# A change to a kernel

A Trainium2 kernel in Tile for eight cores. Each change is traced through the code before it is run; then its result is given, and at the end why.

## The reference

~~~python
import numpy as np
import jax
import jax.numpy as jnp
def _softmax(x, axis=-1):
    return jax.nn.softmax(x, axis=axis)
def _gelu(x):
    return jax.nn.gelu(x, approximate=True)
def _silu(x):
    return jax.nn.silu(x)
def _sigmoid(x):
    return jax.nn.sigmoid(x)
def _layernorm(x, axis=-1, eps=1e-05):
    m = jnp.mean(x, axis=axis, keepdims=True)
    v = jnp.var(x, axis=axis, keepdims=True)
    return (x - m) / jnp.sqrt(v + eps)
def _scatter_add(tgt, idx, src, axis=0):
    return tgt.at[idx].add(src)
def _segment_sum(src, seg, n):
    return jax.ops.segment_sum(src, seg, n)
kernel_name = 'mk_flamingo_gated_d1_seqx_r8_f744bf'
def setup_float32(seed: int=0):
    np.random.seed(seed)
    _w = jnp.asarray
    def _rec_inputs():
        import jax
        import jax.numpy as jnp
        _rk = jax.random.key(0)
        x = 7.22e-05 + 1 * jax.random.normal(jax.random.fold_in(_rk, 1), (32, 128, 128), jnp.float32)
        _lenS = 128 - jax.random.randint(jax.random.fold_in(_rk, 7), (32,), 0, max(1, 128 // 4) + 1, jnp.int32)
        _lenS2 = 128 - jax.random.randint(jax.random.fold_in(_rk, 8), (32,), 0, max(1, 128 // 4) + 1, jnp.int32)
        _ctx_1024P = jax.random.normal(jax.random.fold_in(_rk, 11), (32, 16, 128), jnp.float32)
        _ctx_1024c = jax.random.dirichlet(jax.random.fold_in(_rk, 511), 0.3 * jnp.ones((16,), jnp.float32), (32, 128))
        _ctx_1024t = jnp.einsum('bsk,bkd->bsd', _ctx_1024c, _ctx_1024P)
        _ctx_1024t = _ctx_1024t * jax.lax.rsqrt(jnp.mean(jnp.square(_ctx_1024t)) + 1e-12) * 0.953939
        ctx_1024 = 4.13588e-05 + 0.999923 * (_ctx_1024t + 0.3 * jax.random.normal(jax.random.fold_in(_rk, 611), (32, 128, 128), jnp.float32))
        _g = jax.random.normal(jax.random.fold_in(_rk, 9001), (2, 1), jnp.float32)
        _g = jnp.sign(_g) * jnp.maximum(jnp.abs(_g), 1.0) + (_g == 0) * 1.0
        g_xattn = _g[0]
        g_ffn = _g[1]
        return (x, ctx_1024, g_xattn, g_ffn)
    x, ctx_1024, g_xattn, g_ffn = _rec_inputs()
    def _L0_xattn_setup():
        import jax, jax.numpy as jnp
        import numpy as np
        D_MODEL = 128
        H = 16
        D_K = D_MODEL // H
        key = jax.random.key(0)
        ks = jax.random.split(key, 8)
        B, S = (4, 256)
        q = jax.random.normal(ks[0], (B, S, D_MODEL), dtype=jnp.float32)
        k = jax.random.normal(ks[1], (B, S, D_MODEL), dtype=jnp.float32)
        v = jax.random.normal(ks[2], (B, S, D_MODEL), dtype=jnp.float32)
        scale = 1.0 / np.sqrt(D_MODEL)
        W_q = jax.random.normal(ks[3], (H, D_MODEL, D_K), dtype=jnp.float32) * scale
        W_k = jax.random.normal(ks[4], (H, D_MODEL, D_K), dtype=jnp.float32) * scale
        W_v = jax.random.normal(ks[5], (H, D_MODEL, D_K), dtype=jnp.float32) * scale
        W_o = jax.random.normal(ks[6], (D_MODEL, H * D_K), dtype=jnp.float32) * scale
        b_o = jax.random.normal(ks[7], (D_MODEL,), dtype=jnp.float32) * 0.01
        return {'q': q, 'k': k, 'v': v, 'W_q': W_q, 'W_k': W_k, 'W_v': W_v, 'W_o': W_o, 'b_o': b_o}
    _L0_xattn_all = _L0_xattn_setup()
    _L0_xattn_in = {k: v for k, v in _L0_xattn_all.items() if k in ('W_q', 'W_k', 'W_v', 'W_o', 'b_o')}
    del _L0_xattn_all
    def _L0_ffn_setup():
        import jax, jax.numpy as jnp
        import numpy as np
        EMB = 128
        FF = 4 * EMB
        def _ternary(w):
            scale = jnp.maximum(jnp.mean(jnp.abs(w)), 1e-08)
            w_t = jnp.clip(jnp.round(w / scale), -1.0, 1.0)
            return w + jax.lax.stop_gradient(w_t - w)
        key = jax.random.key(0)
        kx, k1, k2, kb1, kb2 = jax.random.split(key, 5)
        x = jax.random.normal(kx, (4, 256, EMB), dtype=jnp.float32)
        lim1 = 1.0 / np.sqrt(EMB)
        lim2 = 1.0 / np.sqrt(FF)
        W1 = jax.random.uniform(k1, (FF, EMB), jnp.float32, -lim1, lim1)
        b1 = jax.random.uniform(kb1, (FF,), jnp.float32, -lim1, lim1)
        W2 = jax.random.uniform(k2, (EMB, FF), jnp.float32, -lim2, lim2)
        b2 = jax.random.uniform(kb2, (EMB,), jnp.float32, -lim2, lim2)
        return {'x': x, 'W1': W1, 'b1': b1, 'W2': W2, 'b2': b2}
    _L0_ffn_all = _L0_ffn_setup()
    _L0_ffn_in = {k: v for k, v in _L0_ffn_all.items() if k in ('W1', 'b1', 'W2', 'b2')}
    del _L0_ffn_all
    return {'x': x, 'ctx_1024': ctx_1024, 'g_xattn': g_xattn, 'g_ffn': g_ffn, 'L0_xattn_W_q': _L0_xattn_in['W_q'], 'L0_xattn_W_k': _L0_xattn_in['W_k'], 'L0_xattn_W_v': _L0_xattn_in['W_v'], 'L0_xattn_W_o': _L0_xattn_in['W_o'], 'L0_xattn_b_o': _L0_xattn_in['b_o'], 'L0_ffn_W1': _L0_ffn_in['W1'], 'L0_ffn_b1': _L0_ffn_in['b1'], 'L0_ffn_W2': _L0_ffn_in['W2'], 'L0_ffn_b2': _L0_ffn_in['b2']}
def reference_float32(x, ctx_1024, g_xattn, g_ffn, L0_xattn_W_q, L0_xattn_W_k, L0_xattn_W_v, L0_xattn_W_o, L0_xattn_b_o, L0_ffn_W1, L0_ffn_b1, L0_ffn_W2, L0_ffn_b2):
    import jax
    import jax.numpy as jnp
    def _L0_xattn_ref(q, k, v, W_q, W_k, W_v, W_o, b_o):
        import jax, jax.numpy as jnp
        import numpy as np
        D_MODEL = 128
        H = 16
        D_K = D_MODEL // H
        qh = jnp.einsum('bsd,hdk->hbsk', q, W_q)
        kh = jnp.einsum('bsd,hdk->hbsk', k, W_k)
        vh = jnp.einsum('bsd,hdk->hbsk', v, W_v)
        scores = jnp.einsum('hbsk,hbtk->hbst', qh, kh) / jnp.sqrt(jnp.asarray(D_K, qh.dtype))
        attn = jax.nn.softmax(scores, axis=-1)
        out = jnp.einsum('hbst,hbtk->hbsk', attn, vh)
        out = jnp.transpose(out, (1, 2, 0, 3)).reshape(q.shape[0], q.shape[1], H * D_K)
        return out @ W_o.T + b_o
    def _L0_ffn_ref(x, W1, b1, W2, b2):
        import jax, jax.numpy as jnp
        import numpy as np
        EMB = 128
        FF = 4 * EMB
        def _ternary(w):
            scale = jnp.maximum(jnp.mean(jnp.abs(w)), 1e-08)
            w_t = jnp.clip(jnp.round(w / scale), -1.0, 1.0)
            return w + jax.lax.stop_gradient(w_t - w)
        h = jnp.einsum('bsd,fd->bsf', x, _ternary(W1)) + b1
        h = jax.nn.gelu(h, approximate=False)
        out = jnp.einsum('bsf,df->bsd', h, _ternary(W2)) + b2
        return out
    x = x + jnp.tanh(g_xattn[0]) * _L0_xattn_ref(_layernorm(x, axis=-1), ctx_1024, ctx_1024, L0_xattn_W_q, L0_xattn_W_k, L0_xattn_W_v, L0_xattn_W_o, L0_xattn_b_o)
    x = x + jnp.tanh(g_ffn[0]) * _L0_ffn_ref(_layernorm(x, axis=-1), L0_ffn_W1, L0_ffn_b1, L0_ffn_W2, L0_ffn_b2)
    return x
_drawn_inputs = setup_float32
def setup_float32(seed=0):
    import zlib
    import numpy as np
    out = dict(_drawn_inputs(seed))
    spreads = {}
    factors = {'L0_xattn_b_o': 7.742, 'L0_ffn_b1': 8.0, 'L0_ffn_b2': 200.0}
    for name, (base, spread) in spreads.items():
        noise = np.random.default_rng([zlib.crc32(name.encode()), seed]).standard_normal(out[name].shape)
        drawn = base * np.exp(spread * noise) if base else spread * noise
        out[name] = jnp.asarray(drawn.astype(out[name].dtype))
    for name, factor in factors.items():
        out[name] = (out[name] * factor).astype(out[name].dtype)
    return out
def setup_inputs():
    return {k: jnp.asarray(v).astype(jnp.bfloat16) for k, v in setup_float32(0).items()}
def reference(**inputs):
    out = reference_float32(**{k: v.astype(jnp.float32) for k, v in inputs.items()})
    return jax.tree.map(lambda v: v.astype(jnp.bfloat16), out)
~~~

## The kernel

This version passes the check below.

~~~python
import contextlib
import concourse.bass as bass
import concourse.tile as tile
from concourse import mybir
from concourse.libnrt import get_dma_mask_from_physical, logical_to_physical_core_id
BF16 = mybir.dt.bfloat16
F32 = mybir.dt.float32
ACT = mybir.ActivationFunctionType
ALU = mybir.AluOpType
AX = mybir.AxisListType
NB = 4
S = 128
D = 128
H = 16
DK = 8
EPS = 1e-5
SCALE = 1.0 / 8.0**0.5
ORDER = """
    mf nident bn0 m4 sel4 aggr0 eps0 ctr rstd0 wtr ccopy qapply0 bn1 1 qtr0 wcopy bn2 aggr1 aggr2
    wsum0 eps1 3 kmm0 bn3 kmm1 rstd1 qcopy0 aggr3 vmm kcopy0 eps2 qmm0 qmm0b tanh qapply1 rstd2
    qmaska qmask0 qmaskb vcopy wsum1 qapply3 14 scores0 kcopy1 qtr1 wthrmm1 exp0 qapply2 qcopy1
    wthr1 qmm1 scores1 bog qmask1 w2negb obase0 qtr2 exp1 pv0 qcopy2 scores2 w2posb qmm2 wotr exp2
    scores3 woprep qmask2 w2nega pv1 exp3 recip0 scores4 w2posa norm0 qmask3 pv2 exp4 pv3 scores5
    recip1 norm1 otr0 wthrmm0 exp5 ocopy0 scores6 wthr0 w1pos omm0 otr1 pv4 w1neg keep0 pv5 exp6
    ocopy1 scores7 lbn0 recip2 laggr0 norm2 obase1 leps0 omm1 exp7 otr2 pv6 lrstd0 ocopy2 obase2
    recip3a omm2 norm3a lbn2 table pv7 lbn1 wback0 laggr2 recip3b leps2 norm3 lrstd2 laggr1 obase3
    leps1 lapply0 otr3 wback1 wout0 lrstd1 lapply2 ltr0 ocopy3 fb0 lapply1 wout1 ltr2 omm3 lcopy0
    fb1 lbn3 keep1 f10 keep2 lcopy2 laggr3 ltr1 keep3 fb2 leps3 gelu0 lcopy1 fb3 lrstd3 f11 f20
    lapply3 gelu1 f12 fin0 ltr3 gelu2 lcopy3 f21 f13 fin1 f22 gelu3 fin2 f23 fin3
"""
def input_shard_spec():
    eight = ("core_a", "core_b", "hbm")
    return {"x": (eight, None, None), "ctx_1024": (eight, None, None)}
def kernel(tc: tile.TileContext, ins: dict, outs: list) -> None:
    nc = tc.nc
    x, ctx = ins["x"], ins["ctx_1024"]
    out = outs[0]
    Pool = mybir.EngineType.Pool
    SP = mybir.EngineType.SP
    PE, DVE, ACTE = mybir.EngineType.PE, mybir.EngineType.DVE, mybir.EngineType.Activation
    with (
        tc.sbuf_pool(name="const", bufs=1) as const,
        tc.sbuf_pool(name="work", bufs=2) as work,
        tc.psum_pool(name="ps_m", bufs=2) as ps_m,
        tc.psum_pool(name="ps_1", bufs=1) as ps_1,
        contextlib.ExitStack() as stack,
        tc.manual_schedule(engines={PE, DVE, ACTE, Pool, SP}),
    ):
        pools = {"s": stack.enter_context(tc.psum_pool(name="ps_s", bufs=2))}
        ps_s = pools["s"]
        def late_bank(shape, name):
            if "t" not in pools:
                stack.close()
                pools["t"] = stack.enter_context(tc.psum_pool(name="ps_t", bufs=4))
            return pools["t"].tile(shape, F32, name=name, tag="t")
        def bank(shape, dt, name):
            return ps_m.tile(shape, dt, name=name, tag="m")
        xr = const.tile([S, NB, D], BF16, name="xr")
        cr = const.tile([128, 4, D], BF16, name="cr")
        wqkv = const.tile([128, D * DK], BF16, name="wqkv")
        w3 = [ins[f"L0_xattn_W_{n}"].rearrange("h d k -> h (d k)") for n in "qkv"]
        gt = const.tile([128, 2], BF16, name="gt")
        w1n = const.tile([128, 4, D], BF16, name="w1n")
        w2n = const.tile([128, 512], BF16, name="w2n")
        won = const.tile([128, 128], BF16, name="won")
        bo = const.tile([1, 128], BF16, name="bo")
        bias = const.tile([128, 3, 128], BF16, name="bias")
        ones = const.tile([128, 128], BF16, name="ones")
        nc.vector.memset(ones[:], 1.0)
        warm = const.tile([128, 1], F32, name="warm")
        nc.vector.memset(warm[:], 0.0)
        nc.scalar.activation(warm[:], warm[:], ACT.Exp)
        nhalf = const.tile([128, NB], F32, name="nhalf")
        nc.vector.memset(nhalf[:], -0.5)
        onesf = const.tile([128, 128], F32, name="onesf")
        nc.vector.memset(onesf[:], 1.0)
        nc.vector.memset(wqkv[32:64, :], 0.0)
        nc.vector.memset(wqkv[64:128, :], 0.0)
        nc.vector.memset(bias[:], 0.0)
        nc.gpsimd.dma_start(out=cr[:], in_=ctx.rearrange("b (q i) d -> (b q) i d", i=4))
        nc.sync.dma_start(out=xr[:, 0, :], in_=x[0])
        nc.sync.dma_start(out=wqkv[0:16, :], in_=w3[0])
        nc.sync.dma_start(out=wqkv[16:32, :], in_=w3[1])
        nc.sync.dma_start(out=wqkv[32:48, :], in_=w3[2])
        nc.sync.dma_start(out=xr[:, 1:NB, :], in_=x[1:NB].rearrange("b s d -> s b d"))
        nc.sync.dma_start(out=w1n[:], in_=ins["L0_ffn_W1"].rearrange("(c p) d -> p c d", p=128))
        nc.sync.dma_start(out=w2n[:], in_=ins["L0_ffn_W2"][:, :])
        nc.sync.dma_start(out=won[:], in_=ins["L0_xattn_W_o"][:, :])
        nc.sync.dma_start(out=gt[:, 0:1], in_=ins["g_xattn"][:].partition_broadcast(128))
        nc.sync.dma_start(out=gt[:, 1:2], in_=ins["g_ffn"][:].partition_broadcast(128))
        nc.sync.dma_start(out=bo[:], in_=ins["L0_xattn_b_o"][:].unsqueeze(0))
        nc.sync.dma_start(out=bias[0:4, 0, :], in_=ins["L0_ffn_b1"][:].rearrange("(c p) -> c p", c=4))
        nc.sync.dma_start(out=bias[0:1, 1, :], in_=ins["L0_ffn_b2"][:].unsqueeze(0))
        ident = const.tile([128, 128], BF16, name="ident")
        nc.gpsimd.affine_select(
            out=ident[:], in_=ones[:], compare_op=ALU.is_equal, fill=0.0,
            base=0, pattern=[[-1, 128]], channel_multiplier=1,
        )
        mk = const.tile([128, 4, 4], BF16, name="mk")
        nc.gpsimd.affine_select(
            out=mk[:], in_=ones[:, 0:16].rearrange("p (j g) -> p j g", j=4), compare_op=ALU.is_ge, fill=0.0,
            base=0, pattern=[[-8, 4], [-32, 4]], channel_multiplier=1,
        )
        nc.gpsimd.affine_select(
            out=mk[:], in_=mk[:], compare_op=ALU.is_ge, fill=0.0,
            base=7, pattern=[[8, 4], [32, 4]], channel_multiplier=-1,
        )
        mf = const.tile([128, 4], F32, name="mf")
        m4 = const.tile([128, 4, S], BF16, name="m4")
        sel4 = const.tile([128, 4, 128], BF16, name="sel4")
        vau = const.tile([128, NB, H, DK + 1], BF16, name="vau")
        spare = ps_s.tile([128, 2, 512], F32, name="spare", tag="s")
        def spin(n):
            for _ in range(n):
                nc.tensor.matmul(spare[:, 0, 0:128], ones[:], ones[:], start=True, stop=True)
        st1 = const.tile([128, NB, 6], F32, name="st1")
        mv1 = const.tile([128, NB, 2], F32, name="mv1")
        rs1 = const.tile([128, NB], F32, name="rs1")
        xn = const.tile([128, NB, D], BF16, name="xn")
        qbd = [const.tile([128, 4, S], BF16, name=f"qbd{b}") for b in range(NB)]
        def bn(st, src, b):
            nc.vector.bn_stats(st[:, b, :], src[:, b, :])
        def aggr(st, mv, b):
            nc.vector.bn_aggr(mv[:, b, :], st[:, b, :])
        def eps(mv, lo, hi):
            nc.vector.tensor_scalar(out=mv[:, lo:hi, 1], in0=mv[:, lo:hi, 1], scalar1=EPS, scalar2=None, op0=ALU.add)
        def rstd(rs, mv, lo, hi):
            nc.gpsimd.tensor_tensor(out=rs[:, lo:hi], in0=mv[:, lo:hi, 1], in1=nhalf[:, lo:hi], op=ALU.pow)
        def ln_apply(dst, src, b, mv, rs, eng=None):
            (eng or nc.vector).tensor_scalar(
                out=dst, in0=src, scalar1=mv[:, b, 0:1], scalar2=rs[:, b : b + 1],
                op0=ALU.subtract, op1=ALU.mult,
            )
        def tr(src, name):
            p = bank([128, 128], BF16, name)
            nc.tensor.transpose(p[:], src, ident[:])
            return p
        pairs = {0: (0,), 1: (1,), 2: (2, 3)}
        xnT = [const.tile([128, len(p), S], BF16, name=f"xnT{b}") for b, p in pairs.items()]
        qs = {}
        def q_apply(b, eng=None):
            ln_apply(xn[:, b, :], xr[:, b, :], b, mv1, rs1, eng)
        def q_tr(b):
            qs[b] = bank([128, len(pairs[b]), S], BF16, "pxt")
            for i, bb in enumerate(pairs[b]):
                nc.tensor.transpose(qs[b][:, i, :], xn[:, bb, :], ident[:])
        def q_copy(b):
            nc.vector.tensor_copy(xnT[b][:], qs[b][:])
        def q_mm(b):
            qs[b] = bank([128, len(pairs[b]), S], F32, "pq")
            nc.tensor.matmul(qs[b][:], wt[0], xnT[b][:], start=True, stop=True)
        def q_mask(b, lo=0, hi=4):
            q, i = (qs[2], b - 2) if b > 1 else (qs[b], 0)
            nc.vector.tensor_tensor(
                out=qbd[b][:, lo:hi], in0=q[:, i].unsqueeze(1).to_broadcast([128, hi - lo, S]), in1=m4[:, lo:hi],
                op=ALU.mult,
            )
        wt3 = const.tile([128, 3, H, DK], BF16, name="wt3")
        wt = [wt3[:, i].rearrange("d h k -> d (h k)") for i in range(3)]
        def chunk_mask():
            nc.vector.tensor_copy(m4[:], mf[:].unsqueeze(2).to_broadcast([128, 4, S]))
        pT = const.tile([128, NB, H, S], BF16, name="pT")
        x1 = const.tile([128, NB, D], F32, name="x1")
        rec = const.tile([128, NB, H], F32, name="rec")
        units = {}
        def scores(u):
            b, gg = divmod(u, 2)
            ps = ps_s.tile([128, 2, 4, S], F32, name="ps", tag="s")
            units[u] = ps
            if u:
                nc.tensor.matmul(ps[:, 0, 0:2], ones[:], m4[:, 0:2], start=True, stop=True)
            for i in range(2):
                g = 2 * gg + i
                nc.tensor.matmul(
                    ps[:, i], kT[32 * g : 32 * g + 32, b, :], qbd[b][32 * g : 32 * g + 32, :, :], start=True, stop=True
                )
        def expu(u):
            b, gg = divmod(u, 2)
            nc.scalar.activation(
                pT[:, b, 8 * gg : 8 * gg + 8, :], units.pop(u)[:].rearrange("t i j s -> t (i j) s"), ACT.Exp, scale=SCALE
            )
        def pv_unit(u):
            b, gg = divmod(u, 2)
            for h in range(8 * gg, 8 * gg + 8):
                nc.tensor.matmul(po[:, b % 2, h, :], pT[:, b, h, :], vau[:, b, h, :], start=True, stop=True)
        os_ = [const.tile([128, H, DK], BF16, name=f"o{b}") for b in range(NB)]
        def recip(b, lo=0, hi=H):
            nc.vector.reciprocal(rec[:, b, lo:hi], po[:, b % 2, lo:hi, DK])
        def norm(b, lo=0, hi=H):
            nc.vector.tensor_tensor(
                out=os_[b][:, lo:hi, :], in0=po[:, b % 2, lo:hi, 0:DK],
                in1=rec[:, b, lo:hi].unsqueeze(2).to_broadcast([128, hi - lo, DK]), op=ALU.mult,
            )
        oT = [const.tile([128, 128], BF16, name=f"oT{b}") for b in range(NB)]
        ot = {}
        def o_base(b):
            nc.tensor.matmul(x1p[b], ident[:], xr[:, b, :], start=True, stop=False)
            nc.tensor.matmul(x1p[b], ones[:], bias[:, 2, :], start=False, stop=False)
        def o_tr(b):
            ot[b] = tr(os_[b][:].rearrange("s h k -> s (h k)"), "pot")
        def o_copy(b):
            nc.vector.tensor_copy(oT[b][:], ot[b][:])
        def o_mm(b):
            nc.tensor.matmul(x1p[b], oT[b][:], woT[:], start=False, stop=True)
        st2 = const.tile([128, NB, 6], F32, name="st2")
        mv2 = const.tile([128, NB, 2], F32, name="mv2")
        rs2 = const.tile([128, NB], F32, name="rs2")
        mine = [const.tile([128, D], BF16, name=f"mine{b}") for b in range(NB)]
        xT2 = [const.tile([128, S], BF16, name=f"xT2{b}") for b in range(NB)]
        hid = {}
        xn2 = [const.tile([128, D], BF16, name=f"xn2{b}") for b in range(NB)]
        f1t = {}
        def l_apply(b):
            ln_apply(xn2[b][:], x1p[b], b, mv2, rs2)
        def l_tr(b):
            f1t[b] = tr(xn2[b][:], "pxt2")
        def l_copy(b):
            nc.vector.tensor_copy(xT2[b][:], f1t[b][:])
        def keep(b):
            nc.scalar.copy(x1[:, b, :], x1p[b])
        def fb(b):
            hid[b] = late_bank([128, 4, S], "ph")[:]
            nc.tensor.matmul(hid[b], bias[:, 0, :], sel4[:], start=True, stop=False)
        def f1(b):
            for c in range(4):
                nc.tensor.matmul(hid[b][:, c, :], w1T[:, c, :], xT2[b][:], start=False, stop=c == 3)
        def gelu(b):
            hT = const.tile([128, 4, S], BF16, name=f"hT{b}")
            nc.scalar.activation(hT[:], hid[b], ACT.Gelu)
            hid[b] = hT
        def f2(b):
            pf = bank([128, D], F32, "pf")
            nc.tensor.matmul(pf[:], ones[:], bias[:, 1, :], start=True, stop=False)
            for c in range(4):
                nc.tensor.matmul(pf[:], hid[b][:, c, :], w2T[:, c, :], start=False, stop=c == 3)
            hid[b] = pf
        def fin(b):
            nc.vector.scalar_tensor_tensor(
                out=mine[b][:], in0=hid[b][:], scalar=tg[:, 1:2], in1=x1[:, b, :], op0=ALU.mult, op1=ALU.add
            )
        wn = [w1n[:].rearrange("p c d -> p (c d)"), w2n[:]]
        rsum = const.tile([128, 2], F32, name="rsum")
        wabs = const.tile([128, 512], BF16, name="wabs")
        th = const.tile([128, 2], F32, name="th")
        nth = const.tile([128, 2], F32, name="nth")
        wT = [const.tile([128, 4, 128], BF16, name=f"wT{i}") for i in range(2)]
        w1T, w2T = wT
        pos = [const.tile([128, 512], BF16, name=f"pos{i}") for i in range(2)]
        neg = [const.tile([128, 512], BF16, name=f"neg{i}") for i in range(2)]
        nident = const.tile([128, 128], BF16, name="nident")
        def w_sum(i):
            nc.scalar.activation(wabs[:], wn[i], ACT.Abs, accum_out=rsum[:, i : i + 1])
        def w_thr_mm(i):
            qs["t"] = bank([128, 1], F32, "pth")
            nc.tensor.matmul(qs["t"][:], onesf[:], rsum[:, i : i + 1], start=True, stop=True)
        def w_thr(i):
            c = slice(i, i + 1)
            nc.vector.tensor_scalar(
                out=th[:, c], in0=qs["t"][:], scalar1=0.5 / 65536.0, scalar2=0.5e-8, op0=ALU.mult, op1=ALU.max
            )
            nc.vector.tensor_scalar(out=nth[:, c], in0=th[:, c], scalar1=-1.0, scalar2=None, op0=ALU.mult)
        def w_pos(i, eng, lo=0, hi=512):
            eng.tensor_scalar(out=pos[i][:, lo:hi], in0=wn[i][:, lo:hi], scalar1=th[:, i : i + 1], scalar2=None, op0=ALU.is_gt)
        def w_neg(i, eng, lo=0, hi=512):
            eng.tensor_scalar(out=neg[i][:, lo:hi], in0=wn[i][:, lo:hi], scalar1=nth[:, i : i + 1], scalar2=None, op0=ALU.is_lt)
        tg = const.tile([128, 2], F32, name="tg")
        woT = const.tile([128, 128], BF16, name="woT")
        def wo_tr():
            qs["o"] = tr(won[:], "pwo")
        def wo_prep():
            nc.vector.tensor_scalar(out=woT[:], in0=qs["o"][:], scalar1=tg[:, 0:1], scalar2=None, op0=ALU.mult)
        def bog():
            nc.vector.tensor_scalar(out=bias[0:1, 2, :], in0=bo[:], scalar1=tg[0:1, 0:1], scalar2=None, op0=ALU.mult)
        V, G = nc.vector, nc.gpsimd
        cxT = const.tile([128, NB, 4, 32], BF16, name="cxT")
        cxf = cxT[:].rearrange("d b i q -> d (b i q)")
        kT = const.tile([128, NB, S], BF16, name="kT")
        pbank = ps_1.tile([128, 512], F32, name="po", tag="po")
        po = pbank[:, 0 : 2 * H * (DK + 1)].rearrange("p (a h k) -> p a h k", a=2, h=H)
        xbank = ps_1.tile([128, NB, D], F32, name="x1p", tag="x1")
        x1p = [xbank[:, 0], xbank[:, 1], xbank[:, 2], pbank[:, 320:448]]
        hold = {}
        def bn2(b):
            nc.vector.bn_stats(st2[:, b, :], x1p[b])
        def wtr():
            hold["wt"] = pbank[:, 0:192].bitcast(BF16).rearrange("p (k w) -> p k w", w=48)
            v = wqkv[:].rearrange("w (d k) -> w k d", k=DK)
            for k in range(DK):
                nc.tensor.transpose(hold["wt"][:, k, :], v[:, k, :], ident[:, 0:48])
        def wcopy():
            nc.scalar.copy(wt3[:], hold.pop("wt").rearrange("d k (w h) -> d w h k", w=3))
        def ctr():
            hold["c"] = xbank[:].rearrange("p b d -> p (b d)")[:, 0:256].bitcast(BF16).rearrange("p (i c) -> p i c", i=4)
            for i in range(4):
                nc.tensor.transpose(hold["c"][:, i, :], cr[:, i, :], ident[:])
        def ccopy():
            nc.scalar.copy(cxT[:], hold.pop("c").rearrange("d i (b q) -> d b i q", q=32))
        def kmm(part):
            if part == 0:
                nc.tensor.matmul(xbank[:, 0], wt[1], cxf[:, 0:S], start=True, stop=True)
            else:
                hold["k"] = ps_s.tile([128, NB - 1, S], F32, name="pk", tag="s")
                nc.tensor.matmul(hold["k"][:], wt[1], cxf[:, S:], start=True, stop=True)
        def kcopy(part):
            if part == 0:
                nc.scalar.copy(kT[:, 0], xbank[:, 0])
            else:
                nc.vector.tensor_copy(kT[:, 1:NB], hold["k"][:])
        def qmm0b():
            nc.tensor.matmul(pbank[:, 320:448], wt[0], xnT[0][:, 0], start=True, stop=True)
        def qmask0b(j):
            nc.scalar.mul(qbd[0][:, j, :], pbank[:, 320:448], mf[:, j : j + 1])
        def vmm():
            hold["v"] = bank([128, NB, H, DK], F32, "pv")
            for b in range(NB):
                nc.tensor.matmul(
                    hold["v"][:, b].rearrange("t h k -> t (h k)"), cxf[:, S * b : S * b + S], wt[2], start=True, stop=True
                )
        def vcopy():
            nc.vector.tensor_copy(vau[:, :, :, 0:DK], hold["v"][:])
        def do_sel4():
            nc.gpsimd.affine_select(
                out=sel4[:], in_=ones[:].unsqueeze(1).to_broadcast([128, 4, 128]), compare_op=ALU.is_equal, fill=0.0,
                base=0, pattern=[[-1, 4], [0, 128]], channel_multiplier=1,
            )
        def w_back(i):
            hold["w", i] = late_bank([128, 4, 128], "pwt")
            for c in range(4):
                cs = slice(c * 128, c * 128 + 128)
                nc.tensor.matmul(hold["w", i][:, c, :], pos[i][:, cs], ident[:], start=True, stop=False)
                nc.tensor.matmul(hold["w", i][:, c, :], neg[i][:, cs], nident[:], start=False, stop=True)
        steps = {
            "mf": lambda: nc.vector.tensor_reduce(mf[:], mk[:], AX.X, ALU.add),
            "m4": chunk_mask,
            "ctr": ctr, "ccopy": ccopy, "vmm": vmm, "vcopy": vcopy, "sel4": do_sel4, "bog": bog,
            "nident": lambda: nc.gpsimd.tensor_scalar(out=nident[:], in0=ident[:], scalar1=-1.0, scalar2=None, op0=ALU.mult),
            "tanh": lambda: nc.scalar.activation(tg[:], gt[:], ACT.Tanh),
            "wotr": wo_tr, "woprep": wo_prep,
            "w1pos": lambda: w_pos(0, V), "w1neg": lambda: w_neg(0, V),
            "w2posa": lambda: w_pos(1, G, 0, 256), "w2posb": lambda: w_pos(1, G, 256, 512),
            "w2nega": lambda: w_neg(1, G, 0, 256), "w2negb": lambda: w_neg(1, G, 256, 512),
            "recip3a": lambda: recip(3, 0, 8), "norm3a": lambda: norm(3, 0, 8),
            "recip3b": lambda: recip(3, 8, H),
            "table": lambda: nc.scalar.activation(warm[:], warm[:], ACT.Gelu),
            "qmaska": lambda: qmask0b(2), "qmaskb": lambda: qmask0b(3), "qmm0b": qmm0b, "wtr": wtr, "wcopy": wcopy,
        }
        for i in range(2):
            steps |= {
                f"kmm{i}": lambda i=i: kmm(i), f"kcopy{i}": lambda i=i: kcopy(i),
                f"wsum{i}": lambda i=i: w_sum(i), f"wthrmm{i}": lambda i=i: w_thr_mm(i), f"wthr{i}": lambda i=i: w_thr(i),
                f"wback{i}": lambda i=i: w_back(i),
                f"wout{i}": lambda i=i: nc.scalar.copy(wT[i][:], hold["w", i][:]),
            }
        for lo, hi in ((0, 1), (1, 2), (2, 4)):
            steps[f"eps{lo}"] = lambda lo=lo, hi=hi: eps(mv1, lo, hi)
            steps[f"rstd{lo}"] = lambda lo=lo, hi=hi: rstd(rs1, mv1, lo, hi)
        for b in range(NB):
            steps |= {
                f"bn{b}": lambda b=b: bn(st1, xr, b), f"aggr{b}": lambda b=b: aggr(st1, mv1, b),
                f"qapply{b}": lambda b=b: q_apply(b, V if b < 2 else G),
                f"qtr{b}": lambda b=b: q_tr(b), f"qcopy{b}": lambda b=b: q_copy(b), f"qmm{b}": lambda b=b: q_mm(b),
                f"qmask{b}": lambda b=b: q_mask(b, 0, 2 if b == 0 else 4),
                f"recip{b}": lambda b=b: recip(b), f"norm{b}": lambda b=b: norm(b, 8 if b == 3 else 0, H),
                f"otr{b}": lambda b=b: o_tr(b), f"ocopy{b}": lambda b=b: o_copy(b),
                f"obase{b}": lambda b=b: o_base(b), f"omm{b}": lambda b=b: o_mm(b),
                f"lbn{b}": lambda b=b: bn2(b), f"laggr{b}": lambda b=b: aggr(st2, mv2, b),
                f"leps{b}": lambda b=b: eps(mv2, b, b + 1), f"lrstd{b}": lambda b=b: rstd(rs2, mv2, b, b + 1),
                f"lapply{b}": lambda b=b: l_apply(b), f"ltr{b}": lambda b=b: l_tr(b), f"lcopy{b}": lambda b=b: l_copy(b),
                f"keep{b}": lambda b=b: keep(b), f"fb{b}": lambda b=b: fb(b), f"f1{b}": lambda b=b: f1(b),
                f"gelu{b}": lambda b=b: gelu(b), f"f2{b}": lambda b=b: f2(b), f"fin{b}": lambda b=b: fin(b),
            }
        for u in range(2 * NB):
            steps |= {
                f"scores{u}": lambda u=u: scores(u), f"exp{u}": lambda u=u: expu(u), f"pv{u}": lambda u=u: pv_unit(u),
            }
        nc.gpsimd.memset(vau[:, :, :, DK : DK + 1], 1.0)
        spin(20)
        for name in ORDER.split():
            if name.isdigit():
                spin(int(name))
            else:
                steps[name]()
        gat = [nc.dram_tensor(f"gat{b}", [8, S, D], BF16) for b in range(NB)]
        ov = out.rearrange("(r b) s d -> b r (s d)", b=NB)
        with tc.collective(
            replica_groups=[list(range(8))], shared_outs=[e[:] for e in gat], sems=NB
        ) as cc:
            for arm in tc.SwitchCoreId([Pool, SP], n=128):
                phys = int(arm) % 128
                rank = arm.logical % 8
                base = arm.logical - rank
                p_of = [logical_to_physical_core_id(base + r, arm.node_id_4) for r in range(8)]
                if rank == 0:
                    cc.wait_entry_barrier(synchronizes=[gat[NB - 1][:]])
                    for b in range(NB):
                        nc.sync.dma_start(out=out[b], in_=mine[b][:])
                        cc.wait_inc(
                            cc.sems[b],
                            sum(get_dma_mask_from_physical(p_of[r], phys).bit_count() for r in range(1, 8)),
                            acquire=[gat[b][:]],
                        )
                        nc.sync.dma_start(out=ov[b, 1:8], in_=gat[b][1:8].rearrange("r s d -> r (s d)"))
                else:
                    for b in range(NB):
                        cc.remote_dma(
                            gat[b][rank], mine[b][:], remote_sem=cc.sems[b],
                            pid=p_of[0] % 8, routing_id=arm.pa.rid,
                            dma_engine_mask=get_dma_mask_from_physical(phys, p_of[0]),
                        )
~~~

## The check

Each version is built for the chip and then run in the instruction-level simulator with its race detector on. The run must end, and the outputs must be finite and agree with the reference within bounds. A version can fail by a data race, a semaphore race, a deadlock, NaN or inf, wrong values, a read of memory that it has not written, or a refusal by the build. The simulator fills memory that was never written with NaN and refuses most reads of bytes that still belong to an earlier tile. Tile gives a tile its slot at its first write; tiles of one tag take their slots in the order in which the code first writes them, while other ready work may be reordered; a deadlock over slots is found when the kernel is built.

## Change 1, to the kernel above

~~~diff
--- before.py
+++ after.py
@@ -15,18 +15,19 @@
 DK = 8
 EPS = 1e-5
 SCALE = 1.0 / 8.0**0.5
+WSUM_ACT = (False, True)
 ORDER = """
-    mf nident bn0 m4 sel4 aggr0 eps0 ctr rstd0 wtr ccopy qapply0 bn1 1 qtr0 wcopy bn2 aggr1 aggr2
-    wsum0 eps1 3 kmm0 bn3 kmm1 rstd1 qcopy0 aggr3 vmm kcopy0 eps2 qmm0 qmm0b tanh qapply1 rstd2
-    qmaska qmask0 qmaskb vcopy wsum1 qapply3 14 scores0 kcopy1 qtr1 wthrmm1 exp0 qapply2 qcopy1
-    wthr1 qmm1 scores1 bog qmask1 w2negb obase0 qtr2 exp1 pv0 qcopy2 scores2 w2posb qmm2 wotr exp2
-    scores3 woprep qmask2 w2nega pv1 exp3 recip0 scores4 w2posa norm0 qmask3 pv2 exp4 pv3 scores5
-    recip1 norm1 otr0 wthrmm0 exp5 ocopy0 scores6 wthr0 w1pos omm0 otr1 pv4 w1neg keep0 pv5 exp6
-    ocopy1 scores7 lbn0 recip2 laggr0 norm2 obase1 leps0 omm1 exp7 otr2 pv6 lrstd0 ocopy2 obase2
-    recip3a omm2 norm3a lbn2 table pv7 lbn1 wback0 laggr2 recip3b leps2 norm3 lrstd2 laggr1 obase3
-    leps1 lapply0 otr3 wback1 wout0 lrstd1 lapply2 ltr0 ocopy3 fb0 lapply1 wout1 ltr2 omm3 lcopy0
-    fb1 lbn3 keep1 f10 keep2 lcopy2 laggr3 ltr1 keep3 fb2 leps3 gelu0 lcopy1 fb3 lrstd3 f11 f20
-    lapply3 gelu1 f12 fin0 ltr3 gelu2 lcopy3 f21 f13 fin1 f22 gelu3 fin2 f23 fin3
+    mf bn0 sel4 aggr0 m4 eps0 rstd0 1 wtr qapply0 wcopy bn1 2 qtr0 wotr bn2 qcopy0 1 kmm0 aggr1 bn3
+    qmm0 eps1 qmm0b aggr2 kcopy0 kmm1 qmask0 tanh rstd1 qmaska aggr3 qmaskb woprep eps2 qapply1
+    kcopy1 9 scores0 rstd2 wsum0 qtr1 vmm wsum1 qcopy1 qapply3 vcopy 3 qmm1 scores1 exp0 qout1
+    qapply2 wthrmm0 qmask1 wthrmm1 wthr0 exp1 wthr1 bog pv0 w1neg qtr2 scores2 w1pos w2posb qcopy2
+    w1tern pv1 exp2 qmm2 scores3 recip0 w2nega qout2 norm0 qmask2 otr0 obase0 exp3 pv2 ocopy0 w2negb
+    qmask3 scores4 omm0 obase1 w2ternb exp4 scores5 lbn0 laggr0 leps0 pv3 exp5 lrstd0 scores6 recip1
+    norm1 w2posa lapply0 otr1 pv4 exp6 ocopy1 ltr0 pv5 lcopy0 omm1 scores7 w2terna recip2 lbn1 norm2
+    keep1 laggr1 keep0 otr2 pv6 leps1 exp7 ocopy2 obase2 lrstd1 recip3a omm2 norm3a lbn2 table
+    laggr2 pv7 lapply1 fb0 leps2 recip3b lrstd2 fb1 norm3 fb2 ltr1 lapply2 otr3 obase3 f10 ocopy3
+    lcopy1 keep2 omm3 gelu0 f11 lbn3 ltr2 fb3 laggr3 keep3 lcopy2 f20 gelu1 leps3 lrstd3 f12 fin0
+    f21 gelu2 lapply3 fin1 ltr3 f22 lcopy3 f13 fin2 gelu3 f23 fin3
 """
 def input_shard_spec():
     eight = ("core_a", "core_b", "hbm")
@@ -56,12 +57,12 @@
         def bank(shape, dt, name):
             return ps_m.tile(shape, dt, name=name, tag="m")
         xr = const.tile([S, NB, D], BF16, name="xr")
-        cr = const.tile([128, 4, D], BF16, name="cr")
+        cxf = const.tile([128, NB * S], BF16, name="cxf")
         wqkv = const.tile([128, D * DK], BF16, name="wqkv")
         w3 = [ins[f"L0_xattn_W_{n}"].rearrange("h d k -> h (d k)") for n in "qkv"]
         gt = const.tile([128, 2], BF16, name="gt")
-        w1n = const.tile([128, 4, D], BF16, name="w1n")
-        w2n = const.tile([128, 512], BF16, name="w2n")
+        w1n = const.tile([128, 512], BF16, name="w1n")
+        w2n = const.tile([128, D, 4], BF16, name="w2n")
         won = const.tile([128, 128], BF16, name="won")
         bo = const.tile([1, 128], BF16, name="bo")
         bias = const.tile([128, 3, 128], BF16, name="bias")
@@ -69,6 +70,7 @@
         nc.vector.memset(ones[:], 1.0)
         warm = const.tile([128, 1], F32, name="warm")
         nc.vector.memset(warm[:], 0.0)
+        nc.scalar.dma_start_transpose(out=cxf[:], in_=ctx.rearrange("b t d -> (b t) d"))
         nc.scalar.activation(warm[:], warm[:], ACT.Exp)
         nhalf = const.tile([128, NB], F32, name="nhalf")
         nc.vector.memset(nhalf[:], -0.5)
@@ -77,17 +79,18 @@
         nc.vector.memset(wqkv[32:64, :], 0.0)
         nc.vector.memset(wqkv[64:128, :], 0.0)
         nc.vector.memset(bias[:], 0.0)
-        nc.gpsimd.dma_start(out=cr[:], in_=ctx.rearrange("b (q i) d -> (b q) i d", i=4))
         nc.sync.dma_start(out=xr[:, 0, :], in_=x[0])
         nc.sync.dma_start(out=wqkv[0:16, :], in_=w3[0])
         nc.sync.dma_start(out=wqkv[16:32, :], in_=w3[1])
         nc.sync.dma_start(out=wqkv[32:48, :], in_=w3[2])
         nc.sync.dma_start(out=xr[:, 1:NB, :], in_=x[1:NB].rearrange("b s d -> s b d"))
-        nc.sync.dma_start(out=w1n[:], in_=ins["L0_ffn_W1"].rearrange("(c p) d -> p c d", p=128))
-        nc.sync.dma_start(out=w2n[:], in_=ins["L0_ffn_W2"][:, :])
         nc.sync.dma_start(out=won[:], in_=ins["L0_xattn_W_o"][:, :])
         nc.sync.dma_start(out=gt[:, 0:1], in_=ins["g_xattn"][:].partition_broadcast(128))
         nc.sync.dma_start(out=gt[:, 1:2], in_=ins["g_ffn"][:].partition_broadcast(128))
+        nc.sync.dma_start_transpose(out=w1n[:], in_=ins["L0_ffn_W1"][:, :])
+        nc.sync.dma_start_transpose(
+            out=w2n[:].rearrange("f d c -> f (d c)"), in_=ins["L0_ffn_W2"].rearrange("d (c f) -> (d c) f", c=4)
+        )
         nc.sync.dma_start(out=bo[:], in_=ins["L0_xattn_b_o"][:].unsqueeze(0))
         nc.sync.dma_start(out=bias[0:4, 0, :], in_=ins["L0_ffn_b1"][:].rearrange("(c p) -> c p", c=4))
         nc.sync.dma_start(out=bias[0:1, 1, :], in_=ins["L0_ffn_b2"][:].unsqueeze(0))
@@ -123,7 +126,7 @@
         def aggr(st, mv, b):
             nc.vector.bn_aggr(mv[:, b, :], st[:, b, :])
         def eps(mv, lo, hi):
-            nc.vector.tensor_scalar(out=mv[:, lo:hi, 1], in0=mv[:, lo:hi, 1], scalar1=EPS, scalar2=None, op0=ALU.add)
+            nc.gpsimd.tensor_scalar(out=mv[:, lo:hi, 1], in0=mv[:, lo:hi, 1], scalar1=EPS, scalar2=None, op0=ALU.add)
         def rstd(rs, mv, lo, hi):
             nc.gpsimd.tensor_tensor(out=rs[:, lo:hi], in0=mv[:, lo:hi, 1], in1=nhalf[:, lo:hi], op=ALU.pow)
         def ln_apply(dst, src, b, mv, rs, eng=None):
@@ -149,8 +152,11 @@
         def q_mm(b):
             qs[b] = bank([128, len(pairs[b]), S], F32, "pq")
             nc.tensor.matmul(qs[b][:], wt[0], xnT[b][:], start=True, stop=True)
+        qT = {b: const.tile([128, len(p), S], BF16, name=f"qT{b}") for b, p in pairs.items() if b}
+        def q_out(b):
+            nc.vector.tensor_copy(qT[b][:], qs[b][:])
         def q_mask(b, lo=0, hi=4):
-            q, i = (qs[2], b - 2) if b > 1 else (qs[b], 0)
+            q, i = (qs[0], 0) if b == 0 else (qT[1], 0) if b == 1 else (qT[2], b - 2)
             nc.vector.tensor_tensor(
                 out=qbd[b][:, lo:hi], in0=q[:, i].unsqueeze(1).to_broadcast([128, hi - lo, S]), in1=m4[:, lo:hi],
                 op=ALU.mult,
@@ -168,7 +174,8 @@
             ps = ps_s.tile([128, 2, 4, S], F32, name="ps", tag="s")
             units[u] = ps
             if u:
-                nc.tensor.matmul(ps[:, 0, 0:2], ones[:], m4[:, 0:2], start=True, stop=True)
+                n = 4 if u > 1 else 2
+                nc.tensor.matmul(ps[:, 0, 0:n], ones[:], m4[:, 0:n], start=True, stop=True)
             for i in range(2):
                 g = 2 * gg + i
                 nc.tensor.matmul(
@@ -238,31 +245,38 @@
             nc.vector.scalar_tensor_tensor(
                 out=mine[b][:], in0=hid[b][:], scalar=tg[:, 1:2], in1=x1[:, b, :], op0=ALU.mult, op1=ALU.add
             )
-        wn = [w1n[:].rearrange("p c d -> p (c d)"), w2n[:]]
+        wn = [w1n[:], w2n[:].rearrange("f d c -> f (d c)")]
         rsum = const.tile([128, 2], F32, name="rsum")
         wabs = const.tile([128, 512], BF16, name="wabs")
         th = const.tile([128, 2], F32, name="th")
-        nth = const.tile([128, 2], F32, name="nth")
         wT = [const.tile([128, 4, 128], BF16, name=f"wT{i}") for i in range(2)]
         w1T, w2T = wT
-        pos = [const.tile([128, 512], BF16, name=f"pos{i}") for i in range(2)]
-        neg = [const.tile([128, 512], BF16, name=f"neg{i}") for i in range(2)]
-        nident = const.tile([128, 128], BF16, name="nident")
-        def w_sum(i):
-            nc.scalar.activation(wabs[:], wn[i], ACT.Abs, accum_out=rsum[:, i : i + 1])
+        wsrc = [w1n[:].rearrange("d (c f) -> d c f", c=4), w2n[:].rearrange("f d c -> f c d")]
+        pos = [const.tile([128, 4, 128], BF16, name=f"pos{i}") for i in range(2)]
+        neg = [const.tile([128, 4, 128], BF16, name=f"neg{i}") for i in range(2)]
+        def w_sum(i, act):
+            if act:
+                nc.scalar.activation(wabs[:], wn[i], ACT.Abs, accum_out=rsum[:, i : i + 1])
+            else:
+                nc.vector.tensor_reduce(rsum[:, i : i + 1], wn[i], AX.X, ALU.add, apply_absolute_value=True)
         def w_thr_mm(i):
-            qs["t"] = bank([128, 1], F32, "pth")
-            nc.tensor.matmul(qs["t"][:], onesf[:], rsum[:, i : i + 1], start=True, stop=True)
+            qs["t", i] = bank([128, 1], F32, "pth")
+            nc.tensor.matmul(qs["t", i][:], onesf[:], rsum[:, i : i + 1], start=True, stop=True)
         def w_thr(i):
-            c = slice(i, i + 1)
             nc.vector.tensor_scalar(
-                out=th[:, c], in0=qs["t"][:], scalar1=0.5 / 65536.0, scalar2=0.5e-8, op0=ALU.mult, op1=ALU.max
-            )
-            nc.vector.tensor_scalar(out=nth[:, c], in0=th[:, c], scalar1=-1.0, scalar2=None, op0=ALU.mult)
-        def w_pos(i, eng, lo=0, hi=512):
-            eng.tensor_scalar(out=pos[i][:, lo:hi], in0=wn[i][:, lo:hi], scalar1=th[:, i : i + 1], scalar2=None, op0=ALU.is_gt)
-        def w_neg(i, eng, lo=0, hi=512):
-            eng.tensor_scalar(out=neg[i][:, lo:hi], in0=wn[i][:, lo:hi], scalar1=nth[:, i : i + 1], scalar2=None, op0=ALU.is_lt)
+                out=th[:, i : i + 1], in0=qs["t", i][:], scalar1=0.5 / 65536.0, scalar2=0.5e-8, op0=ALU.mult, op1=ALU.max
+            )
+        def w_pos(i, eng, lo=0, hi=4):
+            eng.tensor_scalar(
+                out=pos[i][:, lo:hi], in0=wsrc[i][:, lo:hi], scalar1=th[:, i : i + 1], scalar2=None, op0=ALU.is_gt
+            )
+        def w_neg(i, eng, lo=0, hi=4):
+            eng.tensor_scalar(
+                out=neg[i][:, lo:hi], in0=wsrc[i][:, lo:hi], scalar1=-1.0, scalar2=th[:, i : i + 1],
+                op0=ALU.mult, op1=ALU.is_gt,
+            )
+        def w_tern(i, eng, lo=0, hi=4):
+            eng.tensor_tensor(out=wT[i][:, lo:hi], in0=pos[i][:, lo:hi], in1=neg[i][:, lo:hi], op=ALU.subtract)
         tg = const.tile([128, 2], F32, name="tg")
         woT = const.tile([128, 128], BF16, name="woT")
         def wo_tr():
@@ -270,10 +284,8 @@
         def wo_prep():
             nc.vector.tensor_scalar(out=woT[:], in0=qs["o"][:], scalar1=tg[:, 0:1], scalar2=None, op0=ALU.mult)
         def bog():
-            nc.vector.tensor_scalar(out=bias[0:1, 2, :], in0=bo[:], scalar1=tg[0:1, 0:1], scalar2=None, op0=ALU.mult)
+            nc.gpsimd.tensor_scalar(out=bias[0:1, 2, :], in0=bo[:], scalar1=tg[0:1, 0:1], scalar2=None, op0=ALU.mult)
         V, G = nc.vector, nc.gpsimd
-        cxT = const.tile([128, NB, 4, 32], BF16, name="cxT")
-        cxf = cxT[:].rearrange("d b i q -> d (b i q)")
         kT = const.tile([128, NB, S], BF16, name="kT")
         pbank = ps_1.tile([128, 512], F32, name="po", tag="po")
         po = pbank[:, 0 : 2 * H * (DK + 1)].rearrange("p (a h k) -> p a h k", a=2, h=H)
@@ -289,12 +301,6 @@
                 nc.tensor.transpose(hold["wt"][:, k, :], v[:, k, :], ident[:, 0:48])
         def wcopy():
             nc.scalar.copy(wt3[:], hold.pop("wt").rearrange("d k (w h) -> d w h k", w=3))
-        def ctr():
-            hold["c"] = xbank[:].rearrange("p b d -> p (b d)")[:, 0:256].bitcast(BF16).rearrange("p (i c) -> p i c", i=4)
-            for i in range(4):
-                nc.tensor.transpose(hold["c"][:, i, :], cr[:, i, :], ident[:])
-        def ccopy():
-            nc.scalar.copy(cxT[:], hold.pop("c").rearrange("d i (b q) -> d b i q", q=32))
         def kmm(part):
             if part == 0:
                 nc.tensor.matmul(xbank[:, 0], wt[1], cxf[:, 0:S], start=True, stop=True)
@@ -305,7 +311,7 @@
             if part == 0:
                 nc.scalar.copy(kT[:, 0], xbank[:, 0])
             else:
-                nc.vector.tensor_copy(kT[:, 1:NB], hold["k"][:])
+                nc.scalar.copy(kT[:, 1:NB], hold["k"][:])
         def qmm0b():
             nc.tensor.matmul(pbank[:, 320:448], wt[0], xnT[0][:, 0], start=True, stop=True)
         def qmask0b(j):
@@ -323,22 +329,16 @@
                 out=sel4[:], in_=ones[:].unsqueeze(1).to_broadcast([128, 4, 128]), compare_op=ALU.is_equal, fill=0.0,
                 base=0, pattern=[[-1, 4], [0, 128]], channel_multiplier=1,
             )
-        def w_back(i):
-            hold["w", i] = late_bank([128, 4, 128], "pwt")
-            for c in range(4):
-                cs = slice(c * 128, c * 128 + 128)
-                nc.tensor.matmul(hold["w", i][:, c, :], pos[i][:, cs], ident[:], start=True, stop=False)
-                nc.tensor.matmul(hold["w", i][:, c, :], neg[i][:, cs], nident[:], start=False, stop=True)
         steps = {
             "mf": lambda: nc.vector.tensor_reduce(mf[:], mk[:], AX.X, ALU.add),
             "m4": chunk_mask,
-            "ctr": ctr, "ccopy": ccopy, "vmm": vmm, "vcopy": vcopy, "sel4": do_sel4, "bog": bog,
-            "nident": lambda: nc.gpsimd.tensor_scalar(out=nident[:], in0=ident[:], scalar1=-1.0, scalar2=None, op0=ALU.mult),
+            "vmm": vmm, "vcopy": vcopy, "sel4": do_sel4, "bog": bog,
             "tanh": lambda: nc.scalar.activation(tg[:], gt[:], ACT.Tanh),
             "wotr": wo_tr, "woprep": wo_prep,
-            "w1pos": lambda: w_pos(0, V), "w1neg": lambda: w_neg(0, V),
-            "w2posa": lambda: w_pos(1, G, 0, 256), "w2posb": lambda: w_pos(1, G, 256, 512),
-            "w2nega": lambda: w_neg(1, G, 0, 256), "w2negb": lambda: w_neg(1, G, 256, 512),
+            "w1pos": lambda: w_pos(0, V), "w1neg": lambda: w_neg(0, V), "w1tern": lambda: w_tern(0, V),
+            "w2posa": lambda: w_pos(1, G, 0, 2), "w2posb": lambda: w_pos(1, G, 2, 4),
+            "w2nega": lambda: w_neg(1, G, 0, 2), "w2negb": lambda: w_neg(1, G, 2, 4),
+            "w2terna": lambda: w_tern(1, G, 0, 2), "w2ternb": lambda: w_tern(1, G, 2, 4),
             "recip3a": lambda: recip(3, 0, 8), "norm3a": lambda: norm(3, 0, 8),
             "recip3b": lambda: recip(3, 8, H),
             "table": lambda: nc.scalar.activation(warm[:], warm[:], ACT.Gelu),
@@ -347,9 +347,7 @@
         for i in range(2):
             steps |= {
                 f"kmm{i}": lambda i=i: kmm(i), f"kcopy{i}": lambda i=i: kcopy(i),
-                f"wsum{i}": lambda i=i: w_sum(i), f"wthrmm{i}": lambda i=i: w_thr_mm(i), f"wthr{i}": lambda i=i: w_thr(i),
-                f"wback{i}": lambda i=i: w_back(i),
-                f"wout{i}": lambda i=i: nc.scalar.copy(wT[i][:], hold["w", i][:]),
+                f"wsum{i}": lambda i=i: w_sum(i, WSUM_ACT[i]), f"wthrmm{i}": lambda i=i: w_thr_mm(i), f"wthr{i}": lambda i=i: w_thr(i),
             }
         for lo, hi in ((0, 1), (1, 2), (2, 4)):
             steps[f"eps{lo}"] = lambda lo=lo, hi=hi: eps(mv1, lo, hi)
@@ -359,6 +357,7 @@
                 f"bn{b}": lambda b=b: bn(st1, xr, b), f"aggr{b}": lambda b=b: aggr(st1, mv1, b),
                 f"qapply{b}": lambda b=b: q_apply(b, V if b < 2 else G),
                 f"qtr{b}": lambda b=b: q_tr(b), f"qcopy{b}": lambda b=b: q_copy(b), f"qmm{b}": lambda b=b: q_mm(b),
+                f"qout{b}": lambda b=b: q_out(b),
                 f"qmask{b}": lambda b=b: q_mask(b, 0, 2 if b == 0 else 4),
                 f"recip{b}": lambda b=b: recip(b), f"norm{b}": lambda b=b: norm(b, 8 if b == 3 else 0, H),
                 f"otr{b}": lambda b=b: o_tr(b), f"ocopy{b}": lambda b=b: o_copy(b),
@@ -379,7 +378,9 @@
             if name.isdigit():
                 spin(int(name))
             else:
+                print('STEPDBG', name, nc.next_id(), flush=True)
                 steps[name]()
+                print('STEPEND', name, nc.next_id(), flush=True)
         gat = [nc.dram_tensor(f"gat{b}", [8, S, D], BF16) for b in range(NB)]
         ov = out.rearrange("(r b) s d -> b r (s d)", b=NB)
         with tc.collective(
~~~

### Trace

1. The diff, hunk by hunk.
 - `WSUM_ACT` is new. `ORDER` is rewritten and drops `ctr`, `ccopy`, `nident`, `wback*` and `wout*`. It gains `qout1/2`, `w1tern`, `w2terna/b`.
 - `cr` goes. `cxf` becomes a [128,512] bf16 tile, `w1n` is [128,512] and `w2n` is [128,128,4].
 - An ACT-queue transposing DMA fills `cxf`. Two SP-queue transposing DMAs fill `w1n` and `w2n`.
 - `eps` and `bog` move to Pool.
 - `qT[1]` and `qT[2]` (bf16) are new, and `q_mask` reads them for b>0.
 - The filler matmul in `scores` has n=4 for u>1.
 - Weight signs are now `pos - neg` written straight into `wT`; the PE route through tag "t" is gone, along with `nth` and `nident`.
 - `kcopy(1)` moves to ACT, `w_sum(0)` to DVE, and prints surround each step.

2. Transposed layouts. `ctx` (b t) d is [512,128], so `cxf[d, b*128+t]`. `kmm` and `vmm` slice `cxf[:, S*b : S*b+S]`, and keys and values share natural t order. W1 is [512,128], so `w1n[d, c*128+f]`; `"d (c f) -> d c f"` gives `w1T[:, c, :]` as [d,f], which `f1` needs as the stationary operand. W2 viewed as `(d c) f` has row 4d+c, so `w2n[f, d, c]` is W2[d, c*128+f], and `f c d` matches `f2`. All three layouts are right.

3. Are the transposing DMAs legal together? They are 2-byte, DRAM to SBUF, 512 rows, issued from SP and ACT. The Trainium skill's DMA page warns that two transposing streams in flight corrupt each other silently, and that the later must wait for the earlier's full count. Tile serializes transposing DMAs on different streams. ACT issues first in program order and waits for nothing on SP, so that wait closes no cycle. Remote data in this code flows only into rank 0's `gat`, after `mine` is computed from all of these tiles; the printed lines send no data back from rank 0.

4. Signs. `w_neg` computes (w*-1) > th, that is w < -th; `pos - neg` is the ternary value. th is 0.5 times the mean over 65536 elements, and both `w_sum` forms sum 512 values per partition for 128 partitions. `qs["t", i]` is keyed per i, which matters because, after `wthrmm0`, `wthrmm1` now precedes `wthr0`. Order: wthr0, w1neg, w1pos, w1tern, then f10 much later. w2posb, w2negb, w2ternb and w2nega, w2posa, w2terna all precede f20. Every operand of the `w2` steps is SBUF, so no PSUM operand keeps them off Pool.

5. Tag "m", two slots, by first write: qtr0, wotr, qmm0, qtr1, vmm, qmm1, wthrmm0, wthrmm1, qtr2, qmm2, otr0, otr1, ltr0, otr2, ltr1, otr3, ltr2, f20, f21, ltr3, f22, f23. It is enough for each that the last reader of the tile two back is earlier.
 - For qmm0 that reader is qcopy0 (earlier), for qtr1 woprep (earlier), for vmm qmask0 (earlier).
 - For qmm1 it is qcopy1, for wthrmm0 vcopy, and for wthrmm1 qout1: all earlier.
 - For otr1 it is qout2. With `qT[2]`, qmask2/3 no longer hold that bank.
 - At the end it is lcopy2 for f21, fin0 for ltr3, fin1 for f22 and lcopy3 for f23. All are listed earlier.

6. Tag "s", two slots of two banks: `spare`, `pk`, then scores0 to 7. Is there a cycle, since `spin(3)` writes `spare` after scores0? Two slots are taken when scores0 first writes. `spare` lives until the `3` before qmm1, later on PE. `pk` is last read by `kcopy1`, which stands before `9 scores0`. Tile allocates from a free pool, so scores0 takes `pk`'s slot after kcopy1. scores1 takes `spare`'s after the `3`. A strict rotation would make scores0 wait on a later PE instruction, but slots come from what is free at first write. After that, scores2 follows exp0, scores3 exp1, scores4 exp2, scores5 exp3, scores6 exp4, scores7 exp5, and no wait points forward.

7. `late_bank` first runs at `fb0`, after exp7 and after the last spin. The pool "t" has four banks for exactly fb0 to fb3. PSUM stays 2 + 2 + 4 banks.

8. Accumulation in `xbank`. The Trainium skill's PSUM page says a `first_mm` clears the written bits of the whole 2 KiB bank on its quadrants. Does an `obase` open while another group is half done? The order is obase0, omm0, obase1, omm1, obase2, omm2, so each group closes before the next start in that bank. kmm0's group is a single matmul before obase0. `x1p[3]` lies in `pbank`: obase3 comes after pv7 and norm3, and only omm3 writes there afterwards. Reads of `x1p[0]` after obase1 find data kept, since only bits clear.

9. `pbank` reuse. wtr writes columns 0:192 and wcopy reads them before qmm0b writes 320:448. qmaska and qmaskb read before pv0. pv4 follows norm0 and pv6 follows norm1 in the list; recip3a and norm3a read only heads 0:8, which pv6 wrote. Cross-engine accesses to a bank within one tensor are serialized by Tile.

10. Query path. qmm1, qout1, qmask1 precede scores2; qmm2, qout2, qmask2, qmask3 precede scores4. `qT[2]` is [128,2,S] and index b-2 is 0 or 1. qbd[0] is covered by qmask0 (j 0:2), qmaska (2) and qmaskb (3) before scores0. The extra rounding to bf16 is the rounding `qbd` already made with 0/1 masks.

11. The filler with n=4 writes 4*128 fp32, one full bank, and the i=0 matmul with `start=True` overwrites it. m4 is complete long before.

12. Normalizations: eps0, rstd0, qapply0; eps1, rstd1, qapply1; eps2 after aggr3, then rstd2 before qapply3 and qapply2. For each b, lbn, laggr, leps, lrstd, lapply, ltr, lcopy, f1 appear in that order. Both Pool steps stay in the same partitions. keep0 to keep3 precede their `fin`.

13. `tanh` precedes woprep and bog; bog precedes obase0. `bias` is zeroed before bog writes row 0 of index 2. No read of removed `cr`, `nth`, `nident` or `cxT` remains.

14. The prints call `nc.next_id()`. The printed lines do not show that method; at most it consumes an identifier. They suggest someone mapping instructions to steps.

15. Weighing. No certain fault was found. The riskiest new access is `spin(3)` on `spare` after scores0; `kcopy1` standing before `scores0` closes it by freeing the other slot. The second risk is the pair of transposing queues, closed by Tile's serialization. The forecast is a pass, with a deadlock over tag "s" as the main alternative.

Verdict before the run: it passes the check (chance of passing: 75 in 100).

### Result

The version passed the check.

## Why change 1 passed

A near version gave wrong values:

~~~text
AssertionError: relative error 3.779372e-01 > 2e-2
assert 0.3779372227962753 < 0.02
~~~

From that version to this one:

~~~diff
--- before.py
+++ after.py
@@ -261,9 +261,9 @@
                 nc.vector.tensor_reduce(rsum[:, i : i + 1], wn[i], AX.X, ALU.add, apply_absolute_value=True)
         def w_thr_mm(i):
-            qs["t"] = bank([128, 1], F32, "pth")
-            nc.tensor.matmul(qs["t"][:], onesf[:], rsum[:, i : i + 1], start=True, stop=True)
+            qs["t", i] = bank([128, 1], F32, "pth")
+            nc.tensor.matmul(qs["t", i][:], onesf[:], rsum[:, i : i + 1], start=True, stop=True)
         def w_thr(i):
             nc.vector.tensor_scalar(
-                out=th[:, i : i + 1], in0=qs["t"][:], scalar1=0.5 / 65536.0, scalar2=0.5e-8, op0=ALU.mult, op1=ALU.max
+                out=th[:, i : i + 1], in0=qs["t", i][:], scalar1=0.5 / 65536.0, scalar2=0.5e-8, op0=ALU.mult, op1=ALU.max
             )
         def w_pos(i, eng, lo=0, hi=4):
@@ -379,5 +379,7 @@
                 spin(int(name))
             else:
+                print('STEPDBG', name, nc.next_id(), flush=True)
                 steps[name]()
+                print('STEPEND', name, nc.next_id(), flush=True)
         gat = [nc.dram_tensor(f"gat{b}", [8, S, D], BF16) for b in range(NB)]
         ov = out.rearrange("(r b) s d -> b r (s d)", b=NB)
~~~

The place most easily broken is the threshold hand-over. `ORDER` now runs `wthrmm0 qmask1 wthrmm1 wthr0 exp1 wthr1`, so both PE sums are issued before either is read. The line that keeps this right is `qs["t", i] = bank([128, 1], F32, "pth")`, with `in0=qs["t", i][:]` in `w_thr`.

The near version used the one key `qs["t"]`. `wthrmm1` replaced the entry, and `wthr0` then read the sum of W2. The rule comes from the code: a dictionary entry is looked up when the step runs, and Tile orders the tile it is handed, whichever that is. No access was unordered or unwritten, so the only symptom was `relative error 3.779372e-01 > 2e-2`.

The size is plausible. W1 is drawn within 1/sqrt(128) and W2 within 1/sqrt(512), half of that. `th[:, 0:1]` therefore came out near half its due value, and about an eighth of the W1 entries turned from 0 to plus or minus 1. That share is worked out, not run.

The earlier passing kernel also had one key. Its order `wthrmm1 ... wthr1 ... wthrmm0 ... wthr0` read each sum before the next replaced it. The other differing lines only print.

On a chip. No chip run of this version is shown, and a pass in the simulator leaves that open.

The trace in hindsight. The forecast was right. Step 4 decided it: it saw that "`wthrmm1` now precedes `wthr0`" and that the key per i matters, which is exactly the near version's fault. Step 15 did not rank it, naming tag "s" and the transposing queues instead.

The slot walk of step 5 recounts correctly, as do the score order of step 6 and the eight banks of step 7.

Step 14 rested on a method not printed; the pass shows that the build accepts it. The pass also settles the deadlock doubt over tag "s". Step 3's remark on `mine` orders the senders only, not rank 0's own transposes. The Trainium skill's hang condition needs a cycle of writes, and the printed data goes one way; the entry barrier's traffic is not printed.

To carry over. When a reordered step list moves a second producer ahead of the first one's consumer, check every dictionary entry that both producers set: a shared key hands the consumer the wrong tile, with every access properly ordered.
